# A change to a kernel

A Trainium2 kernel in raw Bass. Each change is traced through the code before it is run; then its result is given, and at the end why.

## The inputs

From the reference program:

~~~python
kernel_name = 'mk_xattn_ffn_d2_seqx_r8_c8e7ea'
~~~

The reference program's inputs, by name, type and shape:

~~~text
x: float32 [8, 128, 256]
ctx_2048: float32 [8, 128, 256]
L0_xattn_ssm_kernel: float32 [16, 256]
L0_xattn_D: float32 [16]
L0_ffn_Wr: float32 [256, 8]
L0_ffn_Wg: float32 [8, 256, 256]
L0_ffn_Wu: float32 [8, 256, 256]
L0_ffn_Wd: float32 [8, 256, 256]
L1_xattn_theta_w: float32 [64, 128]
L1_xattn_theta_b: float32 [64]
L1_xattn_phi_w: float32 [64, 128]
L1_xattn_phi_b: float32 [64]
L1_xattn_g_w: float32 [64, 128]
L1_xattn_g_b: float32 [64]
L1_xattn_ln_gamma: float32 [64, 256]
L1_xattn_ln_beta: float32 [64, 256]
L1_xattn_out_w: float32 [128, 64]
L1_xattn_out_b: float32 [128]
L1_ffn_gate_w: float32 [32, 256]
L1_ffn_w11: float32 [32, 128, 256]
L1_ffn_w33: float32 [32, 128, 256]
L1_ffn_w22: float32 [32, 256, 128]
L1_ffn_sw1: float32 [256, 256]
L1_ffn_sw2: float32 [256, 256]
L1_ffn_sw3: float32 [256, 256]
~~~

## The kernel

This version passes the check below. Parts that the changes do not touch are left out, as marked.

~~~python
from contextlib import ExitStack
import concourse.bass as bass
from concourse import mybir
P = 128
B, S, D = 8, 128, 256
TOK = B * S
KB = D // P
HALF = TOK // 2
HEADS, HD = 16, 8
PAIRS = HD * HD
KPAD = P - 1 + D + 1
UP_W = 2 * D
LAT = 64
E0, UNITS0 = 8, 16
E1, UNITS1 = 32, 34
GROUPS, GSIZE, TOPG, TOPK1 = 8, 4, 4, 6
ROUTE_SCALE = 2.5
SWIGLU_LIMIT = 7.0
EPS = 1e-5
TILES, TILE = (3, 2), (104, 112)
CHUNK = tuple(c * t for c, t in zip(TILES, TILE))
TOPK = (2, TOPK1)
EXPERTS = (E0, E1)
UPE = (2, 1)
MAXC = tuple(-(-(TOK * k // c + e) * u // 4) * 4 // u for k, e, u, c in zip(TOPK, EXPERTS, UPE, CHUNK))
# ... lines 26 to 32 stand in the diff
EARLY, INIT1 = 24, 12
TOEPS = 4
ROW = D + 4
NOWHERE = 1 << 24
LOWEST = -3.0e38
TAKEN = 9.0
PAD = -5.0
def build(nc, x_d, ctx_d, ctxr_d, filt_d, skip_d, wr_d, up0_d, down0_d, theta_d, theta_b_d, phi_d, phi_b_d, g_d, g_b_d,
          gamma_d, beta_d, outw_d, outb_d, gate_d, up1_d, down1_d, out_d, filt_s, rows_s, y0_s, y1_s):
    f32, f32r, i32 = mybir.dt.float32, mybir.dt.float32r, mybir.dt.int32
    ACT = mybir.ActivationFunctionType
    ALU = mybir.AluOpType
    AX = mybir.AxisListType
    def view(t, offset, dims):
        base = t[:]
        return bass.AP(base.tensor, base.offset + offset, [list(base.ap[0])] + [list(d) for d in dims])
    with ExitStack() as stack:
# ... lines 50 to 65 left out
        hT_hi = sb("hT_hi", [P, KB, TOK], f32r)
        hT_lo = sb("hT_lo", [P, KB, TOK], f32r)
# ... lines 68 to 70 left out
        up_raw = [sb(f"up_raw{i}", [P, UP_W]) for i in range(4)]
        down_raw = [sb(f"down_raw{i}", [P, D]) for i in range(4)]
        w_hi = [sb(f"w_hi{i}", [P, UP_W], f32r) for i in range(2)]
        w_lo = [sb(f"w_lo{i}", [P, UP_W], f32r) for i in range(2)]
# ... lines 75 to 94 left out
        before = sb("before", [P, P])
# ... lines 96 to 99 left out
        slot_i = sb("slot_i", [P, TOPK1, B], i32)
# ... lines 101 to 110 left out
        ids = sb("ids", [P, TOPK1 - BUFS, B], i32)
        experts_i = [sb(f"experts_i{i}", [1, MAXC[1]], i32) for i in range(2)]
        more_f = sb("more_f", [1, 1])
        more_i = [sb(f"more_i{i}", [1, 1], i32) for i in range(2)]
# ... lines 115 to 145 left out
        def pre_home(e):
            own, e = PRES - 4, e - PRE[1][0]
# ... lines 148 to 152 left out
        def scoped(name, shape, dt=f32):
            return scope.enter_context(nc.sbuf_tensor(name, shape, dt))
        ctxr_sb = scoped("ctxr_sb", [P, KB, B, P])
        toep = [scoped(f"toep{i}", [P, D]) for i in range(TOEPS)]
        kv = [scoped(f"kv{i}", [P, KB, B * PAIRS]) for i in range(2)]
        qT = scoped("qT", [P, HEADS, KB, B * HD])
        prod = [scoped(f"prod{i}", [P, KB * B, HD, HD]) for i in range(2)]
        scope.close()
        phT = scoped("phT", [LAT, B, D])
        gx = scoped("gx", [P, B, KB, LAT])
        prob = [scoped(f"prob{i}", [P, KB, D]) for i in range(2)]
        probT = [scoped(f"probT{i}", [P, KB, D]) for i in range(2)]
        tx = scoped("tx", [LAT, B, D])
        scope.close()
        up_copy = [scoped(f"up_copy{i}", [P, HALF]) for i in range(2)]
        silu_g = [scoped(f"silu_g{i}", [P, HALF]) for i in range(2)]
# ... lines 169 to 175 stand in the diff
        banks = stack.enter_context(nc.psum_tensor("banks", [P, 8 * 512], f32))
        bank = [banks[:, i * 512:(i + 1) * 512] for i in range(8)]
        filt_in, ctx_in, par_in, rw_in = (sem(n) for n in (
            "filt_in", "ctx_in", "par_in", "rw_in"))
        x_in = [sem(f"x_in{i}") for i in range(2)]
        ctxr_in = sem("ctxr_in")
        filt_summed, filt_out = sem("filt_summed"), sem("filt_out")
        toep_in = [sem(f"toep_in{i}") for i in range(TOEPS)]
        pool_made, dve_consts = sem("pool_made"), sem("dve_consts")
        IDENT_MADE, EMPTY_MADE, HALF_MADE, ONES_MADE, POOL_CONSTS = 2, 4, 5, 6, 7
        dve_step = sem("dve_step")
# ... lines 187 to 201 left out
        y_in_done = [[sem(f"y_in_done{k}_{i}") for i in range(4 if k else 2)] for k in range(3)]
# ... lines 203 to 206 left out
        class Ffn:
            def __init__(self, n):
                self.up_in = [sem(f"up_in{n}_{i}") for i in range(4)]
                self.down_in = [sem(f"down_in{n}_{i}") for i in range(4)]
                self.rows_in = [sem(f"rows_in{n}_{i}") for i in range(4 // UPE[n])]
                self.sent = [sem(f"sent{n}_{i}") for i in range(4 // UPE[n])]
                (self.w_hi_made, self.w_split, self.xT_turned, self.x_hi_made, self.x_split, self.up_done,
                 self.silu_made, self.hid_made, self.down_done, self.y_made, self.ticked) = (
                    sem(f"{name}{n}") for name in (
                        "w_hi_made", "w_split", "xT_turned", "x_hi_made", "x_split", "up_done", "silu_made",
                        "hid_made", "down_done", "y_made", "ticked"))
# ... lines 218 to 231 left out
        up_d, down_d, y_s = [up0_d, up1_d], [down0_d, down1_d], [y0_s, y1_s]
        MAXT = [MAXC[n] * UPE[n] // 4 for n in range(2)]
        MINT = [EXPERTS[n] * UPE[n] // 4 for n in range(2)]
        FIXED = [MINT[n] - 2 for n in range(2)]
        def step_slot(i, r, ahead):
            return (r + ahead) % 4, i + (r + ahead) // 4
        def chunk_of(n, i, r, ahead):
            t = r + ahead
            if UPE[n] == 1:
                return 4 * i + t, True, True, t % 4, i + t // 4
            return 2 * i + t // 2, t % 2 == 0, t % 2 == 1, (t // 2) % 2, i + t // 4
        def run_steps(eng, n, step):
            for i in range(FIXED[n]):
                for r in range(4):
                    step(i, r, i == 0, False)
            turns, more = load_turns(eng, n)
            with eng.Fori(FIXED[n], more + (MINT[n] - 1)) as i:
                for r in range(4):
                    step(i, r, False, False)
# ... lines 251 to 256 stand in the diff
            eng.wait_ge(table_made, n + 1)
            more = eng.value_load(more_i[n][0:1, 0:1], min_val=0, max_val=MAXT[n] - MINT[n])
            return more + MINT[n], more
        BY_DVE, LATE_ACT = (4, 5), (6, 7)
        def wait_normed(eng, k, batches):
            eng.wait_ge(normed[1], 6 * k + min(batches, 4) + max(batches - 6, 0))
            if batches > 4:
# ... lines 264 to 271 stand in the diff
            return bank[2 + par][:, 0:KB * CHUNK[1]].rearrange("p (k c) -> p k c", k=KB)
        def y_home(n, par, t):
            first = 6 * 512 if n == 0 else (4 + par) * 512
            return banks[0:TILE[n], first + t * D:first + (t + 1) * D]
        def is_pre(n, c):
            return isinstance(c, int) and PRE[n][0] <= c < PRE[n][1]
        def weights_in(f, n, kind, c, slot, filled):
            if is_pre(n, c):
                return pre_in, 32 * PRES
            skipped = 0 if isinstance(c, int) and c < PRE[n][0] else (PRE[n][1] - PRE[n][0]) // 4
            return (f.up_in, f.down_in)[kind][slot], 16 * (filled - skipped) + 16
        def up_home(n, c, slot):
            return pre_home(c)[:, 0:UP_W] if is_pre(n, c) else up_raw[slot][:]
        def down_home(n, c, slot):
            return pre_home(c)[:, UP_W:UP_W + D] if is_pre(n, c) else down_raw[slot][:]
# ... lines 287 to 296 left out
        def _(sp):
# ... lines 298 to 305 left out
            def load_toeplitz(h):
                src = bass.AP(filt_s.tensor, filt_s.offset + h * KPAD, [[1, P], [1, D]])
# ... lines 308 to 311 left out
            chunk_rows = [rows_s[ROW0[n]:ROW0[n] + MAXC[n] * CHUNK[n]] for n in range(2)]
            rows_v = [chunk_rows[n].rearrange("(c p) w -> p c w", p=TILE[n]) for n in range(2)]
            def empty_rows(n, chunk, count):
                sp.dma_start(rows_v[n][:, chunk * TILES[n]:(chunk + count) * TILES[n]],
                             empty[0:TILE[n]].unsqueeze(1).to_broadcast([TILE[n], count * TILES[n], ROW]))\
# ... lines 317 to 327 left out
            for n in range(2):
                f, upe = ffns[n], UPE[n]
                if n == 1:
# ... lines 331 to 335 left out
                    for e in range(*PRE[1]):
                        if e == PRE[1][1] - 4:
                            sp.wait_ge(ctx_added, 1)
                            sp.wait_ge(th_done, 4)
                        if e == PRE[1][1] - 2:
                            sp.wait_ge(sc_done, B)
                        sp.dma_start(pre_home(e)[:, 0:UP_W], up1_d[e]).then_inc(pre_in, 16)
                        sp.dma_start(pre_home(e)[:, UP_W:UP_W + D], down1_d[e]).then_inc(pre_in, 16)
# ... lines 344 to 348 left out
                rows = chunk_rows[n].rearrange("(c t p) w -> c p t w", t=TILES[n], p=TILE[n])
                def units(i, r, last):
                    ahead = 2 // upe
                    if isinstance(i, int):
                        c = chunk_of(n, i, r, 0)[0]
                        return c, c + ahead, c + ahead
                    if last:
                        t = r // upe
                        return ADDED[n] + t, ADDED[n] + t + ahead, MAXC[n] - PER_TURN[n] + t + ahead
                    c = chunk_of(n, i, r, 0)[0]
                    code = sp.value_load(experts_i[n][0:1, bass.ds(c - FIXED_CHUNKS[n], 1)], min_val=0,
                                         max_val=MAXC[n] * EXPERTS[n] ** 2 - 1)
                    return code % EXPERTS[n], (code // EXPERTS[n]) % EXPERTS[n], code // EXPERTS[n] ** 2
                def of_unit(w, e, part):
                    if isinstance(e, int):
                        return w[n][e * upe + part]
                    return w[n][bass.ds(e * upe + part, 1)].squeeze(0)
                def rows_of(c):
                    return rows[c] if isinstance(c, int) else rows[bass.ds(c, 1)].squeeze(0)
                def load(dst, src, done):
                    sp.dma_start(dst, src).then_inc(done, 16)
                for r in range(2):
                    if r < 2 // upe:
                        wait_sent(r)
                        load(rowbuf[r][0:TILE[n], 0:TILES[n]], rows_of(r), f.rows_in[r])
                    if not is_pre(n, r):
                        load(up_raw[r][:], of_unit(up_d, r // upe, r % upe), f.up_in[r])
                held = [None]
                def step(i, r, first, last):
                    s = 4 * i + r
                    if r % upe == 0:
                        held[0] = units(i, r, last)
                    here, later, region = held[0]
                    own, own_later = (upe == 1 and is_pre(n, s + t) for t in (0, 2))
                    down_src = None if own else of_unit(down_d, here, r % upe)
                    if first and not own:
# ... lines 385 to 387 left out
                    if not (last and r >= 2):
                        c, first_unit, _, cslot, _ = chunk_of(n, i, r, 2)
                        slot, _ = step_slot(i, r, 2)
                        up_src, rows_src = None if own_later else of_unit(up_d, later, r % upe), rows_of(region)
                        if not first:
                            sp.wait_ge(f.w_split, s - 1)
                        elif r >= 2:
                            sp.wait_ge(f.w_split, r - 1)
                            if upe == 1:
                                sp.wait_ge(f.x_split, r - 1)
                            else:
                                sp.wait_ge(f.x_split, 1)
                        if first and first_unit:
                            wait_sent(c)
                        if first_unit:
                            load(rowbuf[cslot][0:TILE[n], 0:TILES[n]], rows_src, f.rows_in[cslot])
                        if not own_later:
                            load(up_raw[slot][:], up_src, f.up_in[slot])
                    if not first and not own:
                        sp.wait_ge(f.down_done, s - 3)
                        load(down_raw[r][:], down_src, f.down_in[r])
                def load_y(k):
# ... lines 410 to 413 left out
                    for i in range(parts):
                        sp.dma_start(y_in[k][:, w * i:w * i + w],
                                     y_s[n][k * TOK + w * i * P:k * TOK + (w * i + w) * P]
                                     .rearrange("(b p) d -> p b d", p=P)).then_inc(y_in_done[k % 3][i], 16)
                per_turn = 4 // upe
                early = TOPK[n] - per_turn
                turns = run_steps(sp, n, step)
                if early:
                    for slot in range(per_turn):
                        sp.wait_ge(f.sent[slot], 16 * TILES[n] * (turns - 1))
                    for k in range(early):
                        load_y(k)
                for slot in range(per_turn):
                    sp.wait_ge(f.sent[slot], 16 * TILES[n] * turns)
                    load_y(early + slot)
# ... lines 429 to 434 left out
        def _(pool):
# ... lines 436 to 441 left out
            nc.gpsimd.memset(empty[:, D + 1:D + 2].bitcast(i32), NOWHERE).then_inc(pool_made, 1)
            nc.gpsimd.memset(minus_half[:], -0.5).then_inc(pool_made, 1)
            def power(k):
                for g in range(2):
                    bs = slice(4 * g, 4 * g + 4)
# ... lines 447 to 471 left out
            for n in range(2):
                c, first, last, add = CHUNK[n], ADDED[n], MAXC[n] - PER_TURN[n], EXPERTS[n] - PER_TURN[n]
                for table, step, base, base_last in ((main_row[n], c, 0, last * c),
                                                     (jump_row[n], -c, (first - 1) * c, (first - 1 - last) * c)):
# ... lines 476 to 480 left out
            nc.gpsimd.iota(staged[:, :, :, D + 1].bitcast(i32), pattern=[[P, B], [TOK, BUFS]], base=0,
# ... lines 482 to 486 left out
            for n in range(2):
                f = ffns[n]
                if n == 1:
                    for u in range(2):
                        pool.wait_ge(s_w_hi, u + 1)
                        nc.gpsimd.tensor_tensor(w_lo[u][:], up_raw[u][:], w_hi[u][:].bitcast(f32), ALU.subtract)\
# ... lines 493 to 508 left out
                    .then_inc(nth_made, 1)
                pool.wait_ge(rows_init, 16 * (HEADS // 2 - 1 + (EARLY, MAXC[1])[n] // INIT1))
                for k in range(TOPK[n]):
                    pool.wait_ge(slots_made, n * TOPK[0] + k + 1)
                    for b in range(B):
                        if k == 0:
                            pool.wait_ge(h_staged, n * B + b + 1)
                        nc.gpsimd.indirect_dma_start(
                            out=rows_s, out_offset=bass.IndirectOffsetOnAxis(ap=slot_i[:, k, b:b + 1], axis=0),
                            in_=staged[:, b, k % BUFS, :], in_offset=None).then_inc(rows_sent[k], 16)
                def send(i, r, ahead):
# ... lines 520 to 526 stand in the diff
                    if not isinstance(c, int) or c == fixed:
                        nc.gpsimd.tensor_tensor(tick[:], ident[0:1, 0:1], ident[0:1, 0:1], ALU.mult)\
# ... lines 529 to 542 stand in the diff
                    pool.wait_ge(ctx_in, 16)
                    nc.gpsimd.tensor_tensor(x_sb[:], x_sb[:], ctx_sb[:], ALU.add).then_inc(ctx_added, 1)
                    def power2(g):
                        pool.wait_ge(var2_ready, g + 1)
                        bs = slice(4 * g, 4 * g + 4)
                        nc.gpsimd.tensor_tensor(rstd2[:, bs], veps2[:, bs], minus_half[0:LAT].to_broadcast([LAT, 4]),
                                                ALU.pow).then_inc(rstd2_ready, 1)
                    def gamma(c):
                        pool.wait_ge(z_made, 2 * c + 2)
                        chunk = tx[:, 2 * c:2 * c + 2]
                        nc.gpsimd.tensor_tensor(chunk, chunk, gamma_sb[:].unsqueeze(1).to_broadcast([LAT, 2, D]),
# ... lines 554 to 566 left out
        def _(act):
# ... lines 568 to 575 left out
            def normalise_group(k, g):
                act.wait_ge(shift_ready, 2 * k + g + 1)
                for b in (LATE_ACT if g else range(4)):
                    nc.scalar.activation(h_sb[:, b], x_sb[:, b], ACT.Identity, bias=shift[:, b:b + 1],
                                         scale=rstd[:, b:b + 1]).then_inc(normed[1], 1)
            def load_table(func, place):
                nc.scalar.activation(idle[:, place:place + 1], ident[0:1, 0:1], func)
# ... lines 583 to 585 left out
            for n, w in enumerate((wr_sb, gate_sb)):
                nc.scalar.activation(rw[n][:, :, 0:EXPERTS[n]], w[:], ACT.Copy).then_inc(rw_hi_made, 1)
            act.wait_ge(pool_made, IDENT_MADE)
            for c in range(4):
                act.wait_ge(att_turned, c + 1)
                for blk in range(KB):
                    src = bank[c][:].rearrange("p (b k h i) -> p k b h i", b=2, k=KB, i=HD)[:, blk]
                    dst = qT[:, :, blk].rearrange("p h (b i) -> p b h i", i=HD)[:, 2 * c:2 * c + 2]
                    last = nc.scalar.activation(dst, src, ACT.Copy)
                last.then_inc(q_copied, 1)
            for n in range(2):
                f, ne = ffns[n], EXPERTS[n]
                load_table((ACT.Exp, ACT.Sigmoid)[n], 2 * n)
                if n == 1:
                    act.wait_ge(s_up_in, 64)
                    for u in range(2):
                        nc.scalar.activation(w_hi[u][:], up_raw[u][:], ACT.Copy).then_inc(s_w_hi, 1)
                for c in range(4):
# ... lines 604 to 607 left out
                    nc.scalar.activation(hT_hi[:, k, half * HALF:(half + 1) * HALF], bank[c][:], ACT.Copy)\
                        .then_inc(hT_hi_made, 1)
                for c in range(2):
                    act.wait_ge(lgT_done, 2 * n + c + 1)
                    nc.scalar.activation(up_copy[c][0:2 * ne, :], bank[4 + c][0:2 * ne, :], ACT.Copy)\
# ... lines 613 to 619 left out
                def shared_silu(q):
# ... lines 621 to 623 left out
                    nc.scalar.activation(silu_g[q % 2][:], bank[4][:], ACT.Silu).then_inc(s_silu, 1)
                    act.wait_ge(s_u_done, q + 1)
                    nc.scalar.activation(up_copy[q % 2][:], bank[5][:], ACT.Copy).then_inc(s_u_copied, 1)
                for b in range(B):
# ... lines 628 to 630 left out
                    nc.scalar.activation(staged[:, b, 0:copies, 0:D],
                                         h_sb[:, b].unsqueeze(1).to_broadcast([P, copies, D]), ACT.Copy)\
                        .then_inc(h_staged, 1)
                if n == 0:
                    load_table(ACT.Silu, 1)
                if n == 1:
                    shared_silu(2)
                    shared_silu(3)
                    for c in range(4):
                        act.wait_ge(s_down, 4)
                        half, k = c % 2, c // 2
                        nc.scalar.activation(yT[:, k, half * HALF:(half + 1) * HALF], bank[c][:], ACT.Copy)\
                            .then_inc(yT_copied, 1)
                def high_parts(i, r, ahead):
                    c, first_unit, _, cslot, _ = chunk_of(n, i, r, ahead)
# ... lines 646 to 657 stand in the diff
                        return
                    act.wait_ge(f.down_done, 4 * i + r + ahead + 1)
# ... lines 660 to 680 stand in the diff
                for c in range(4):
                    act.wait_ge(th_done, c + 1)
                    nc.scalar.activation(thT[0:LAT, 2 * c:2 * c + 2].rearrange("p b t -> p (b t)"), bank[c][0:LAT, :],
                                         ACT.Identity, bias=theta_b[:]).then_inc(th_copied, 1)
                normalise_group(2, 0)
                normalise_group(2, 1)
                for c in range(4):
                    act.wait_ge(ph_done, c + 1)
                    nc.scalar.activation(phT[:, 2 * c:2 * c + 2].rearrange("p b t -> p (b t)"), bank[4 + c][0:LAT, :],
                                         ACT.Identity, bias=phi_b[:]).then_inc(ph_copied, 1)
                def exps(b):
# ... lines 692 to 699 left out
                def copy_pT(b):
# ... lines 701 to 703 left out
                    nc.scalar.activation(probT[b % 2][:].rearrange("p k t -> p (k t)"), bank[6 + b % 2][:], ACT.Copy)\
                        .then_inc(pT_copied, 1)
                def copy_tx(b):
                    act.wait_ge(tx_done, b + 1)
                    nc.scalar.activation(tx[:, b], bank[2 + b % 2][0:LAT, 0:D], ACT.Copy).then_inc(tx_copied, 1)
                def spread_out(g):
                    act.wait_ge(shift_made, g + 1)
                    for b in range(4 * g, 4 * g + 4):
                        nc.scalar.activation(tx[:, b], tx[:, b], ACT.Identity, scale=rstd2[:, b:b + 1],
# ... lines 713 to 731 left out
        def _(dve):
# ... lines 733 to 745 left out
            def variances(k, g):
# ... lines 747 to 749 left out
                bs = slice(4 * g, 4 * g + 4)
                nc.vector.tensor_scalar(veps[:, bs], mv[:, bs, 1], EPS, None, ALU.add).then_inc(var_ready, 1)
            def shifts1(k, g):
                bs = slice(4 * g, 4 * g + 4)
# ... lines 754 to 756 left out
            def norm_step(k, q):
# ... lines 758 to 761 left out
                elif q == 3:
                    variances(k, 1)
                    shifts1(k, 1)
                    for b in BY_DVE:
                        nc.vector.tensor_scalar(h_sb[:, b, :], x_sb[:, b, :], mv[:, b, 0:1], rstd[:, b:b + 1],
                                                ALU.subtract, ALU.mult).then_inc(normed[0], 1)
            def split_rows(n, c):
                dve.wait_ge(hT_hi_made, 4 * n + c + 1)
                half, k = c // 2, c % 2
                cols = slice(half * HALF, (half + 1) * HALF)
                nc.vector.tensor_tensor(hT_lo[:, k, cols], bank[c][:], hT_hi[:, k, cols].bitcast(f32),
                                        ALU.subtract).then_inc(hT_lo_made, 1)
            def add_banks(turned, wait, first_bank, added=0):
                for c in range(4):
                    dve.wait_ge(turned, wait + c)
# ... lines 777 to 795 left out
            for n, w in enumerate((wr_sb, gate_sb)):
                dve.wait_ge(rw_hi_made, n + 1)
                e = EXPERTS[n]
                nc.vector.tensor_tensor(rw[n][:, :, e:2 * e], w[:], rw[n][:, :, 0:e].bitcast(f32), ALU.subtract)\
# ... lines 800 to 824 left out
            for n in range(2):
                f, upe = ffns[n], UPE[n]
# ... lines 827 to 829 left out
                if n == 0:
# ... lines 831 to 837 left out
                    nc.vector.tensor_tensor(ex[:], logit[:, :, 0:E0], top8[:, :, 0:1].to_broadcast([P, B, E0]),
                                            ALU.subtract).then_inc(act_gate_in, 1)
# ... lines 840 to 854 left out
                else:
# ... lines 856 to 875 left out
                    for bh in range(2):
                        bs = slice(4 * bh, 4 * bh + 4)
# ... lines 878 to 906 left out
                link(nc.vector.tensor_scalar(ch, have, float(CHUNK[n]), None, ALU.is_gt))
                for more in range(2, -(-TOK // CHUNK[n])):
                    link(nc.vector.scalar_tensor_tensor(out=ch, in0=have, scalar=float(more * CHUNK[n]), in1=ch,
# ... lines 910 to 913 left out
                link(nc.vector.scalar_tensor_tensor(out=jump[:, 0:ne], in0=before_e, scalar=float(CHUNK[n]),
                                                    in1=jump_row[n][:], op0=ALU.mult, op1=ALU.add))
                link(nc.vector.scalar_tensor_tensor(out=sf, in0=within, scalar=float(CHUNK[n]),
# ... lines 917 to 921 left out
                def chunk_table():
                    ahead, per_turn, added = 2 // UPE[n], PER_TURN[n], float(ADDED[n])
                    count = MAXC[n] - FIXED_CHUNKS[n]
                    no = chunk_no[:, FIXED_CHUNKS[n]:MAXC[n] + ahead]
                    expert, extra, tail = (t[:, 0:count + ahead] for t in (expert_f, extra_f, is_last))
                    ends, over = ends_f[:, 0:ne], past[:, 0:count + ahead, 0:ne]
                    link(nc.vector.tensor_scalar(ends, ce[0:1], added, None, ALU.add))
                    link(nc.vector.tensor_tensor(over, ends.unsqueeze(1).to_broadcast([1, count + ahead, ne]),
                                                 no.unsqueeze(2).to_broadcast([1, count + ahead, ne]), ALU.is_le))
# ... lines 931 to 941 left out
                    link(nc.vector.scalar_tensor_tensor(out=extra, in0=no, scalar=last_f[:], in1=expert,
                                                        op0=ALU.subtract, op1=ALU.subtract))
# ... lines 944 to 950 left out
                    link(nc.vector.scalar_tensor_tensor(out=extra[:, ahead:], in0=extra[:, ahead:], scalar=float(ne),
                                                        in1=expert[:, ahead:], op0=ALU.mult, op1=ALU.add))
                    link(nc.vector.scalar_tensor_tensor(out=experts_i[n][:, 0:count], in0=extra[:, ahead:],
# ... lines 954 to 956 left out
                def shared_hid(q):
# ... lines 958 to 960 left out
                    nc.vector.tensor_tensor(hid[q % 2][:], silu_g[q % 2][:], up_copy[q % 2][:], ALU.mult)\
                        .then_inc(s_hid, 1)
                for k in range(TOPK[n]):
# ... lines 964 to 970 left out
                    if k >= BUFS:
                        dve.wait_ge(rows_sent[k - BUFS], 16 * B * (2 if k - BUFS < TOPK[0] else 1))
                        link(nc.vector.tensor_copy(staged[:, :, k - BUFS, D + 1].bitcast(i32), ids[:, k - BUFS]))
                    for values, buf in ((sf, pick[0]), (g[:], pick[1])):
                        pk = buf[:, :, 0:ne]
                        link(nc.vector.scalar_tensor_tensor(out=pk, in0=nth[:, :, 0:ne], scalar=float(k + 1),
                                                            in1=values, op0=ALU.is_equal, op1=ALU.mult))
                        if values is sf:
                            link(nc.vector.tensor_reduce(slot_k[:], pk, AX.X, ALU.add))
                            link(nc.vector.tensor_scalar(slot_i[:, k, :], slot_k[:], float(ROW0[n]), None,
                                                         ALU.add))
                        else:
                            nc.vector.tensor_reduce(staged[:, :, k % BUFS, D], pk, AX.X, ALU.add).then_inc(slots_made, 1)
                if n == 1:
                    add_banks(y_turned, 1, 4)
                def low_parts(i, r, ahead):
# ... lines 987 to 1025 stand in the diff
                for k in range(TOPK[n]):
                    parts = PARTS[n][k]
                    w = B // parts
                    for i in range(parts):
                        dve.wait_ge(y_in_done[k % 3][i], y_loaded(n, k, i))
                        if k:
                            of_before = PARTS[n][k - 1]
                            dve.wait_ge(y_in_used, used(n, k - 1) + i * of_before // parts + 1)
                        part = x_sb[:, w * i:w * i + w]
                        nc.vector.tensor_tensor(part, part, y_in[k][:, w * i:w * i + w], ALU.add)\
                            .then_inc(x_added if k == last_k else y_in_used, 1)
# ... lines 1037 to 1067 left out
                def spread_rows(g):
                    bs = slice(4 * g, 4 * g + 4)
                    dve.wait_ge(mean_done, g + 1)
                    link(nc.vector.tensor_copy(mean_all[:, bs], bank[1][0:LAT, 16 * g:16 * g + 4]))
                    link(nc.vector.tensor_tensor(dev[:, bs], mv2[:, bs, 0], mean_all[:, bs], ALU.subtract))
                    link(nc.vector.tensor_tensor(dev[:, bs], dev[:, bs], dev[:, bs], ALU.mult))
                    nc.vector.tensor_tensor(spread[:, bs], dev[:, bs], mv2[:, bs, 1], ALU.add).then_inc(dev_in, 1)
                def variance(g):
                    bs = slice(4 * g, 4 * g + 4)
# ... lines 1077 to 1079 left out
                def shifts(g):
                    bs = slice(4 * g, 4 * g + 4)
# ... lines 1082 to 1127 left out
        def _(pe):
# ... lines 1129 to 1158 left out
            def three_passes(out, w, xs, start, stop):
                (wh, wl), (xh, xl) = w, xs
                nc.tensor.matmul(out, wh, xh, start=start, stop=False)
                nc.tensor.matmul(out, wh, xl, start=False, stop=False)
                return nc.tensor.matmul(out, wl, xh, start=False, stop=stop)
            for n in range(2):
                f, ne, upe = ffns[n], EXPERTS[n], UPE[n]
# ... lines 1166 to 1174 left out
                for half in range(2):
                    pe.wait_ge(hT_lo_made, 4 * n + 2 * half + 2)
                    cols = slice(half * HALF, (half + 1) * HALF)
                    for k in range(KB):
                        for x in (hT_hi, hT_lo):
                            last = nc.tensor.matmul(bank[4 + half][0:2 * ne, :], rw[n][:, k], x[:, k, cols],
                                                    start=(k == 0 and x is hT_hi), stop=(k == KB - 1 and x is hT_lo))
# ... lines 1182 to 1188 left out
                def shared_up(q):
                    u, half = q // 2, q % 2
                    pe.wait_ge(s_w_split, u + 1)
                    cols = slice(half * HALF, (half + 1) * HALF)
                    for m, done in enumerate((s_g_done, s_u_done)):
                        if q:
                            pe.wait_ge((s_silu, s_u_copied)[m], q)
                        for k in range(KB):
                            wc = slice((m * KB + k) * P, (m * KB + k + 1) * P)
                            last = three_passes(bank[4 + m][:], (w_hi[u][:, wc], w_lo[u][:, wc]),
                                                (hT_hi[:, k, cols], hT_lo[:, k, cols]), k == 0, k == KB - 1)
                        last.then_inc(done, 1)
                def shared_down(q):
                    u, half = q // 2, q % 2
                    pe.wait_ge(s_hid, q + 1)
                    for k in range(KB):
                        last = nc.tensor.matmul(bank[2 * k + half][:], down_raw[u][:, k * P:(k + 1) * P],
                                                hid[q % 2][:], start=(u == 0), stop=(u == 1))
# ... lines 1207 to 1234 left out
                def turn_rows(i, r, ahead):
                    c, first_unit, _, slot, filled = chunk_of(n, i, r, ahead)
                    if not first_unit:
                        return
                    pe.wait_ge(f.rows_in[slot], 16 * filled + 16)
                    for t in range(TILES[n]):
                        for k in range(KB):
                            last = nc.tensor.transpose(turned(n, slot % 2)[:, k, t * TILE[n]:(t + 1) * TILE[n]],
                                                       rowbuf[slot][0:TILE[n], t, k * P:(k + 1) * P],
                                                       ident[0:TILE[n], 0:TILE[n]])
                    last.then_inc(f.xT_turned, 1)
                def up(i, r, first):
                    s = 4 * i + r
# ... lines 1248 to 1263 stand in the diff
                    c, first_unit, last_unit, cslot, _ = chunk_of(n, i, r, ahead)
                    slot, filled = step_slot(i, r, ahead)
                    pe.wait_ge(f.hid_made, s + 1)
                    pe.wait_ge(*weights_in(f, n, 1, c, slot, filled))
                    back = (1, 2)[n]
                    if first_unit and not (isinstance(c, int) and c < back):
# ... lines 1270 to 1294 stand in the diff
                pe.wait_ge(ctx_in, 16)
                pe.wait_ge(f.hid_made, 4 * turns)
                for c in range(4):
                    nc.tensor.matmul(bank[c][0:LAT, :], theta_sb[:],
                                     ctx_sb[:, 2 * c:2 * c + 2].rearrange("p b t -> p (b t)"), start=True, stop=True)\
                        .then_inc(th_done, 1)
                for c in range(4):
                    if c == 0:
                        pe.wait_ge(x_added, X_FFN0)
                    wait_normed(pe, 2, 2 * c + 2)
# ... lines 1305 to 1376 left out
def kernel(x, ctx_2048, L0_xattn_ssm_kernel, L0_xattn_D, L0_ffn_Wr, L0_ffn_Wg, L0_ffn_Wu, L0_ffn_Wd,
# ... lines 1378 to 1390 left out
    up0 = np.concatenate([by_hidden(halves(wg)), by_hidden(halves(wu))], axis=2)
# ... lines 1392 to 1399 left out
    arrays = {
# ... lines 1401 to 1408 left out
        "gate": arr(np.asarray(L1_ffn_gate_w).T), "up1": arr(np.concatenate([gate1, up1], axis=2)),
# ... lines 1410 to 1416 left out
    scratch = [nc.dram_tensor(name, shape, f32, kind="Internal").ap() for name, shape in (
        ("filt_s", (HEADS, KPAD)), ("rows_s", (ROW0[1] + MAXC[1] * CHUNK[1], ROW)),
# ... lines 1419 to 1422 left out
~~~

## The check

Each version is built for the chip and then run in the instruction-level simulator with its race detector on. The run must end, and the outputs must be finite and agree with the reference within bounds. A version can fail by a data race, a semaphore race, a deadlock, NaN or inf, wrong values, a read of memory that it has not written, or a refusal by the build. The simulator fills memory that was never written with NaN and refuses most reads of bytes that still belong to an earlier tile.

## Change 1, to the kernel above

~~~diff
--- before.py
+++ after.py
@@ -26,7 +26,7 @@
 ROW0 = (0, MAXC[0] * CHUNK[0])
 PER_TURN = tuple(4 // u for u in UPE)
 ADDED = tuple(e - t for e, t in zip(EXPERTS, PER_TURN))
-PRE = ((0, 0), (11, 23))
+PRE = ((0, 0), (10, 22))
 PRES = PRE[1][1] - PRE[1][0]
 FIXED_CHUNKS = tuple(a - t for a, t in zip(ADDED, PER_TURN))
 BUFS = 3
@@ -169,7 +169,7 @@
         hid = [scoped(f"hid{i}", [P, HALF]) for i in range(2)]
         rowbuf = [scoped(f"rowbuf{i}", [P, TILES[i // 2], ROW]) for i in range(4)]
         meta = [scoped(f"meta{i}", [P, TILES[i // 2], 2]) for i in range(4)]
-        place = [scoped(f"place{i}", [P, TILES[i // 2]], i32) for i in range(4)]
+        place = [scoped(f"place{i}", [P, TILES[i // 2], 2]) for i in range(4)]
         xT_hi = [scoped(f"xT_hi{i}", [P, KB * CHUNK[0]], f32r) for i in range(2)]
         xT_lo = [scoped(f"xT_lo{i}", [P, KB * CHUNK[0]], f32r) for i in range(2)]
         y_sb = [scoped(f"y_sb{i}", [P, TILES[i // 2], D]) for i in range(4)]
@@ -251,6 +251,9 @@
             for r in range(4):
                 step(more + (MINT[n] - 1), r, False, True)
             return turns
+        BEHIND, HOMES = (1, 2), (2, 4)
+        def early(i):
+            return isinstance(i, int) and i < 2
         def is_zero(count):
             return isinstance(count, int) and count == 0
         def load_turns(eng, n):
@@ -264,8 +267,22 @@
                 eng.wait_ge(normed[0], 2 * k + min(batches - 4, 2))
         def gate_up(n, r):
             if n == 0:
-                return bank[2 * r], bank[2 * r + 1]
-            return bank[r][:, 0:CHUNK[1]], bank[r][:, CHUNK[1]:2 * CHUNK[1]]
+                return bank[2 * (r % 2)], bank[2 * (r % 2) + 1]
+            home = bank[(0, 1, 6, 7)[r]]
+            return home[:, 0:CHUNK[1]], home[:, CHUNK[1]:2 * CHUNK[1]]
+        def split_weights(n, r):
+            if n == 0 or r < 2:
+                return w_hi[r % 2][:], w_lo[r % 2][:]
+            cols = slice((r - 2) * UP_W, (r - 1) * UP_W)
+            return hT_hi[:, 0, cols], hT_lo[:, 0, cols]
+        def split_x(n, slot):
+            if n == 0 or slot < 2:
+                return xT_hi[slot % 2][:, 0:KB * CHUNK[n]], xT_lo[slot % 2][:, 0:KB * CHUNK[n]]
+            cols = slice((slot - 2) * HALF, (slot - 2) * HALF + KB * CHUNK[1])
+            return hT_hi[:, 1, cols], hT_lo[:, 1, cols]
+        def of_slot(buf, n, r):
+            first = 0 if n == 0 else r // 2 * CHUNK[1]
+            return buf[r % 2][:, first:first + CHUNK[n]]
         def turned(n, par):
             if n == 0:
                 return banks[:, 4 * 512:6 * 512].rearrange("p (k c) -> p k c", k=KB)[:, :, 0:CHUNK[0]]
@@ -520,7 +537,7 @@
                     c, _, last_unit, slot, _ = chunk_of(n, i, r, ahead)
                     if not last_unit:
                         return
-                    fixed = 4 * FIXED[n] // UPE[n] - 2
+                    fixed = 4 * FIXED[n] // UPE[n] - (2, 1 + BEHIND[1])[n]
                     if not isinstance(c, int):
                         pool.wait_ge(f.ticked, c)
                     pool.wait_ge(f.y_made, c + 1)
@@ -529,14 +546,15 @@
                             .then_inc(f.ticked, fixed + 1 if isinstance(c, int) else 1)
                     for t in range(TILES[n]):
                         nc.gpsimd.indirect_dma_start(
-                            out=y_s[n], out_offset=bass.IndirectOffsetOnAxis(ap=place[slot][0:TILE[n], t:t + 1], axis=0),
+                            out=y_s[n], out_offset=bass.IndirectOffsetOnAxis(ap=place[slot][0:TILE[n], t, 1:2].bitcast(i32), axis=0),
                             in_=y_sb[slot][0:TILE[n], t, :], in_offset=None, bounds_check=TOPK[n] * TOK - 1,
                             oob_is_err=False).then_inc(f.sent[slot], 16)
                 def step(i, r, first, last):
-                    if not (first and r == 0):
-                        send(i, r, -1)
+                    if not (first and r < BEHIND[n]):
+                        send(i, r, -BEHIND[n])
                 turns = run_steps(pool, n, step)
-                send(turns, 0, -1)
+                for back in range(BEHIND[n], 0, -1):
+                    send(turns, 0, -back)
                 if n == 0:
                     power(2)
                     wait_normed(pool, 2, B)
@@ -646,12 +664,12 @@
                     if first_unit:
                         act.wait_ge(f.xT_turned, c + 1)
                         par = cslot % 2
-                        nc.scalar.activation(xT_hi[par][:, 0:KB * CHUNK[n]].rearrange("p (k c) -> p k c", k=KB),
+                        nc.scalar.activation(split_x(n, cslot)[0].rearrange("p (k c) -> p k c", k=KB),
                                              turned(n, par), ACT.Copy)\
                             .then_inc(f.x_hi_made, 1)
                     slot, filled = step_slot(i, r, ahead)
                     act.wait_ge(*weights_in(f, n, 0, c, slot, filled))
-                    nc.scalar.activation(w_hi[slot % 2][:], up_home(n, c, slot), ACT.Copy).then_inc(f.w_hi_made, 1)
+                    nc.scalar.activation(split_weights(n, slot)[0], up_home(n, c, slot), ACT.Copy).then_inc(f.w_hi_made, 1)
                 def take_y(i, r, ahead):
                     c, _, last_unit, slot, _ = chunk_of(n, i, r, ahead)
                     if not last_unit:
@@ -660,21 +678,28 @@
                     for t in range(TILES[n]):
                         last = nc.scalar.activation(y_sb[slot][0:TILE[n], t],
                                                     y_home(n, slot % 2, t),
-                                                    ACT.Copy, scale=meta[slot][0:TILE[n], t, 0:1])
+                                                    ACT.Copy, scale=place[slot][0:TILE[n], t, 0:1])
                     last.then_inc(f.y_made, 1)
                 high_parts(0, 0, 0)
                 high_parts(0, 1, 0)
+                def silu(i, r):
+                    act.wait_ge(f.up_done, 4 * i + r + 1)
+                    nc.scalar.activation(of_slot(silu_g, n, r), gate_up(n, r)[0][:, 0:CHUNK[n]], ACT.Silu)\
+                        .then_inc(f.silu_made, 1)
                 def step(i, r, first, last):
-                    s = 4 * i + r
-                    act.wait_ge(f.up_done, s + 1)
-                    nc.scalar.activation(silu_g[r % 2][:, 0:CHUNK[n]], gate_up(n, r % 2)[0][:, 0:CHUNK[n]], ACT.Silu)\
-                        .then_inc(f.silu_made, 1)
-                    if not (last and r >= 2):
+                    rows_first = n == 1 and not early(i)
+                    if rows_first and not (last and r >= 2):
                         high_parts(i, r, 2)
-                    if not (first and r == 0):
+                    silu(i, r)
+                    if n == 1 and not (first and r < BEHIND[n]):
+                        take_y(i, r, -BEHIND[n])
+                    if not rows_first and not (last and r >= 2):
+                        high_parts(i, r, 2)
+                    if n == 0 and not (first and r == 0):
                         take_y(i, r, -1)
                 turns = run_steps(act, n, step)
-                take_y(turns, 0, -1)
+                for back in range(BEHIND[n], 0, -1):
+                    take_y(turns, 0, -back)
                 if n == 1:
                     continue
                 act.wait_ge(par_in, 160)
@@ -987,39 +1012,41 @@
                     c, first_unit, _, cslot, _ = chunk_of(n, i, r, ahead)
                     if first_unit:
                         dve.wait_ge(f.x_hi_made, c + 1)
-                        par = cslot % 2
                         if not (isinstance(c, int) and c < 4 // upe):
-                            dve.wait_ge(f.y_made, c - 4 // upe + 1)
+                            dve.wait_ge(f.hid_made, 4 * i + r + ahead - 4 + upe)
                         nc.vector.tensor_copy(meta[cslot][0:TILE[n], 0:TILES[n]],
                                               rowbuf[cslot][0:TILE[n], 0:TILES[n], D:D + 2])
-                        cols = slice(0, KB * CHUNK[n])
-                        nc.vector.tensor_tensor(xT_lo[par][:, cols].rearrange("p (k c) -> p k c", k=KB), turned(n, par),
-                                                xT_hi[par][:, cols].bitcast(f32).rearrange("p (k c) -> p k c", k=KB),
+                        high, low = split_x(n, cslot)
+                        nc.vector.tensor_tensor(low.rearrange("p (k c) -> p k c", k=KB), turned(n, cslot % 2),
+                                                high.bitcast(f32).rearrange("p (k c) -> p k c", k=KB),
                                                 ALU.subtract).then_inc(f.x_split, 1)
                     slot, _ = step_slot(i, r, ahead)
                     dve.wait_ge(f.w_hi_made, 4 * i + r + ahead + 1)
-                    nc.vector.tensor_tensor(w_lo[slot % 2][:], up_home(n, c, slot), w_hi[slot % 2][:].bitcast(f32),
-                                            ALU.subtract).then_inc(f.w_split, 1)
+                    high, low = split_weights(n, slot)
+                    nc.vector.tensor_tensor(low, up_home(n, c, slot), high.bitcast(f32), ALU.subtract)\
+                        .then_inc(f.w_split, 1)
                 low_parts(0, 0, 0)
                 low_parts(0, 1, 0)
                 def step(i, r, first, last):
                     s = 4 * i + r
                     _, _, last_unit, cslot, filled = chunk_of(n, i, r, 0)
+                    rows_first = n == 1 and not early(i)
+                    if rows_first and not (last and r >= 2):
+                        low_parts(i, r, 2)
                     dve.wait_ge(f.silu_made, s + 1)
                     if last_unit:
                         if not is_zero(filled):
                             dve.wait_ge(f.sent[cslot], 16 * TILES[n] * filled)
-                        nc.vector.tensor_copy(place[cslot][0:TILE[n], 0:TILES[n]],
-                                              meta[cslot][0:TILE[n], 0:TILES[n], 1].bitcast(i32))
-                    up_v, sg = gate_up(n, r % 2)[1][:, 0:CHUNK[n]], silu_g[r % 2][:, 0:CHUNK[n]]
-                    out = hid[r % 2][:, 0:CHUNK[n]]
+                        nc.vector.tensor_copy(place[cslot][0:TILE[n], 0:TILES[n]], meta[cslot][0:TILE[n], 0:TILES[n]])
+                    up_v, sg = gate_up(n, r)[1][:, 0:CHUNK[n]], of_slot(silu_g, n, r)
+                    out = of_slot(hid, n, r)
                     if n == 0:
                         ins = nc.vector.scalar_tensor_tensor(out=out, in0=sg, scalar=SWIGLU_LIMIT, in1=up_v,
                                                              op0=ALU.min, op1=ALU.mult)
                     else:
                         ins = nc.vector.tensor_tensor(out, sg, up_v, ALU.mult)
                     ins.then_inc(f.hid_made, 1)
-                    if not (last and r >= 2):
+                    if not rows_first and not (last and r >= 2):
                         low_parts(i, r, 2)
                 turns = run_steps(dve, n, step)
                 last_k = TOPK[n] - 1
@@ -1248,16 +1275,15 @@
                     c, _, _, cslot, _ = chunk_of(n, i, r, 0)
                     pe.wait_ge(f.w_split, s + 1)
                     pe.wait_ge(f.x_split, c + 1)
-                    if not (first and r < 2):
-                        pe.wait_ge(f.hid_made, s - 1)
-                    par = cslot % 2
+                    if not (first and r < HOMES[n]):
+                        pe.wait_ge(f.hid_made, s - HOMES[n] + 1)
+                    (wh, wl), (xh, xl) = split_weights(n, r), split_x(n, cslot)
                     for m in range(2):
                         for k in range(KB):
                             wc = slice((m * KB + k) * P, (m * KB + k + 1) * P)
-                            last = three_passes(gate_up(n, r % 2)[m][:, 0:CHUNK[n]],
-                                                (w_hi[r % 2][:, wc], w_lo[r % 2][:, wc]),
-                                                (xT_hi[par][:, k * CHUNK[n]:(k + 1) * CHUNK[n]],
-                                                 xT_lo[par][:, k * CHUNK[n]:(k + 1) * CHUNK[n]]), k == 0, k == KB - 1)
+                            xc = slice(k * CHUNK[n], (k + 1) * CHUNK[n])
+                            last = three_passes(gate_up(n, r)[m][:, 0:CHUNK[n]], (wh[:, wc], wl[:, wc]),
+                                                (xh[:, xc], xl[:, xc]), k == 0, k == KB - 1)
                     last.then_inc(f.up_done, 1)
                 def down(i, r, ahead):
                     s = 4 * i + r + ahead
@@ -1270,25 +1296,34 @@
                         pe.wait_ge(f.y_made, c - back + 1)
                     for t in range(TILES[n]):
                         last = nc.tensor.matmul(y_home(n, cslot % 2, t),
-                                                hid[slot % 2][:, t * TILE[n]:(t + 1) * TILE[n]], down_home(n, c, slot),
+                                                of_slot(hid, n, slot)[:, t * TILE[n]:(t + 1) * TILE[n]],
+                                                down_home(n, c, slot),
                                                 start=first_unit and t % 2 == 0, stop=last_unit and t in (1, TILES[n] - 1),
                                                 skip_group_check=True)
                     last.then_inc(f.down_done, 1)
                 turn_rows(0, 0, 0)
                 if upe == 1:
                     turn_rows(0, 1, 0)
+                def turn_later(i, r):
+                    c, first_unit, _, _, _ = chunk_of(n, i, r, 2)
+                    back = (1, 2)[n]
+                    if first_unit and not (isinstance(c, int) and c < back):
+                        pe.wait_ge(f.x_split, c - back + 1)
+                    turn_rows(i, r, 2)
                 def step(i, r, first, last):
+                    rows_first = n == 1 and not early(i)
+                    if rows_first and not (last and r >= 2):
+                        turn_later(i, r)
                     up(i, r, first)
-                    if not (last and r >= 2):
-                        c, first_unit, _, _, _ = chunk_of(n, i, r, 2)
-                        back = (1, 2)[n]
-                        if first_unit and not (isinstance(c, int) and c < back):
-                            pe.wait_ge(f.x_split, c - back + 1)
-                        turn_rows(i, r, 2)
-                    if not (first and r == 0):
+                    if n == 1 and not (first and r < BEHIND[n]):
+                        down(i, r, -BEHIND[n])
+                    if not rows_first and not (last and r >= 2):
+                        turn_later(i, r)
+                    if n == 0 and not (first and r == 0):
                         down(i, r, -1)
                 turns = run_steps(pe, n, step)
-                down(turns, 0, -1)
+                for back in range(BEHIND[n], 0, -1):
+                    down(turns, 0, -back)
                 if n == 1:
                     continue
                 pe.wait_ge(par_in, 160)
~~~

### Trace

1. Hunks in order.
- `PRE[1]` moves from (11, 23) to (10, 22).
- `place` becomes f32 `[P, TILES, 2]`.
- New names: `BEHIND = (1, 2)`, `HOMES = (2, 4)` and `early`.
- For n=1, `gate_up` uses banks 0, 1, 6, 7. `split_weights` and `split_x` put slots 2 and 3 in `hT_hi`/`hT_lo`. `of_slot` halves `silu_g` and `hid`.
- Pool: `fixed`, the offset AP and the send distance.
- ACT: homes, the scale from `place`, and step order.
- DVE: the meta wait on `y_made` becomes one on `hid_made`; homes and order change.
- PE: the `hid_made` distance, homes, order, and `down` two units behind.

2. Constants. CHUNK = (312, 224), MAXC = (14, 60), MINT = (4, 8), FIXED = (2, 6). Layer 1 therefore has units 0..23 with Python integers, then a dynamic loop.

3. Does the PRE shift keep the load counts? Units 10..21 take each slot three times. Unit 22 has slot 2 and filled 5, so `16 * (filled - skipped) + 16` is 16*(5-3)+16 = 48. Slot 2 was loaded for units 2, 6 and 22, which is 48. Unit 24 on slot 0 gives 64, for loads 0, 4, 8, 24. With `down` two behind, the dynamic i=6, r=0 handles unit 22 as a register, where `is_pre` is false. Unit 22 now really is outside PRE, so the shift is needed and sufficient.

4. Tick on Pool. `fixed` for n=1 is 24-3 = 21. The last integer send is at s=23, c=21, and it raises `ticked` by 22. The next c is 4*6-2 = 22 and waits for 22. Each later send adds 1. For n=0, 4-2 = 2 as before. `chunk_of` with t=-2 gives slot 2 and i-1, which is right. The tail sends -2 and then -1, so every unit goes once.

5. `place`. Both sides of the new `tensor_copy` are f32, and the earlier `rowbuf` to `meta` copy already carried the id bits as f32. The offset operand `place[slot][0:TILE[n], t, 1:2].bitcast(i32)` is [TILE, 1], 4-byte aligned. Who may still read `place[cslot]` when DVE overwrites it? DVE waits `f.sent[cslot]` for 16*TILES*filled, and those sends follow `y_made`, which follows the ACT read. The first ACT read waits `down_done`, which follows `hid_made`, which follows the copy on DVE.

6. Is the removed `y_made` wait missed by `meta`? Only the DVE copy into `place` reads `meta` now. For n=1, c=s+2, the wait is `hid_made` s-1, covering unit s-2, which used that slot. For n=0 at s=2, c=2, the wait is 2: units 0 and 1, so chunk 0 is copied. In both, the awaited `hid` is earlier in DVE's program, so no self-deadlock arises.

7. Sizes. `hT_hi[:, 0, cols]` is 512 wide in 1024; `hT_hi[:, 1, cols]` reaches 512+448 = 960. `of_slot` reaches 448 of 512. A gate and up pair fills 448 of 512 fp32 in one bank, inside the one-bank limit that the Trainium skill's PSUM page states. The gate accumulation group has ended before the up group's start clears the bank's bits. All `hT` pieces are f32r, and DVE bitcasts the high part to f32 as it did before.

8. Could `hT` be overwritten while the layer's own logits or `shared_up` read it? The first ACT write is `high_parts(0, 0, 2)` after `silu(0, 0)`, which waits `up_done` 1. PE issues that `up` after both older readers, and the TensorE page says matmuls complete in program order. DVE's `hT_lo` write waits `w_hi_made` 3 or `x_hi_made` 3, behind the same point. DVE's own `split_rows` reads preceded `hT_lo_made`. Closed.

9. Banks 6 and 7 hold turned shared output read by `add_banks(y_turned, 1, 4)`. PE `up(0, 2)` waits `f.w_split` 3, made by DVE after that call. `turned` stays in banks 2 and 3, `y_home` in 4 and 5, so the four `gate_up` banks are disjoint from both.

10. Reuse at a middle step s=12 (rows first).
- ACT `high_parts` fills unit 14 over unit 10. ACT has passed `silu(11)`, hence `up_done` 12, so `up(10)` is over. DVE's low write follows `w_hi_made` 15.
- PE `up(12)` writes bank 0 over unit 8 and waits `hid_made` 12-4+1 = 9. That covers unit 8's up read, and its gate read came earlier.
- `silu_g` of unit 12 over 8 follows `up_done` 13, behind that wait.
- `hid` of 12 over 8: `down(8)` is at PE step 10, before `up(12)`, whose completion leads through `silu_made` to DVE.
- `turn_later` writes bank 2 over unit 12 and waits `x_split` 13, so DVE has read it, after ACT.

11. Can the new order lock? At s=12 PE's turn needs rows 14. SP loads them at its step 12 after `w_split` 11, which is unit 10, split at DVE step 8. `up(12)` needs unit 12's split, made at DVE step 10. `down(10)` needs `hid` of 10 and `y_made` 9, made by `take_y(8)` at ACT step 10. ACT's `take_y(10)` needs `down(10)`, which follows `up(12)`, needing nothing later from ACT. SP's `down_done` 9 is PE step 10. DVE's place needs chunk 8 sent, at Pool step 10. Every dependency points backwards.

12. First and last trips. For n=1 the four first `up` calls skip `hid_made`; banks 6 and 7 are fresh by step 9, and banks 0 and 1 serve the first two calls as before. For r<2, `down`, `take_y` and `send` are skipped together on all engines. Steps 7 to 8 change only order: early step 7 has already produced parts of unit 9, and step 8 begins unit 10. In the last turn r>=2 skips the look-ahead alike, and tails drain -2 then -1. For n=0 the helpers reduce to the old homes and distances.

13. `early` is also a local name in SP's function, but SP's printed step does not call the function of that name. ACT, DVE and PE show no such local.

14. `y_in` is declared in lines left out. `load_y` starts while the last turn still uses `hT`, so an overlap there cannot be excluded from print; no printed line shows one.

15. Forecast. No fault was found. The riskiest access is the new use of `hT_hi`/`hT_lo` as split homes. Against the earlier readers `up_done` 1 closes it, and between units `silu` and `up_done` do. The remaining doubt is unseen aliasing. A pass is the likely outcome.

Verdict before the run: it passes the check (chance of passing: 77 in 100).

### Result

The version passed the check. It also gave the right result on a Trainium2 chip.

## Why change 1 passed

A near version failed with a data race:

~~~text
RaceCondition: Single-core race (core 0)
WRITE(meta0) without proper synchronization with prior op READ(meta0) which is DVE instruction #170, but this WRITE is only synchronized with DVE instructions through #169.
Prior Instruction I-2577 : DVE TensorCopy wait:S[silu_made0]>=2 out=[dt.float32@place0_set:[[6, 104], [1, 6]]] in=[dt.float32@meta0_set:[[6, 104], [1, 6]]] 
Current Instruction I-2584 : DVE TensorCopy wait:S[x_hi_made0]>=3 out=[dt.float32@meta0_set:[[6, 104], [1, 6]]] in=[dt.float32@rowbuf0_set+256:[[780, 104], [260, 3], [1, 2]]] 
~~~

From that version to this one:

~~~diff
--- before.py
+++ after.py
@@ -27,5 +27,5 @@
 PER_TURN = tuple(4 // u for u in UPE)
 ADDED = tuple(e - t for e, t in zip(EXPERTS, PER_TURN))
-PRE = ((0, 0), (11, 23))
+PRE = ((0, 0), (10, 22))
 PRES = PRE[1][1] - PRE[1][0]
 FIXED_CHUNKS = tuple(a - t for a, t in zip(ADDED, PER_TURN))
@@ -1013,9 +1013,10 @@
                     if first_unit:
                         dve.wait_ge(f.x_hi_made, c + 1)
-                        par = cslot % 2
+                        if not (isinstance(c, int) and c < 4 // upe):
+                            dve.wait_ge(f.hid_made, 4 * i + r + ahead - 4 + upe)
                         nc.vector.tensor_copy(meta[cslot][0:TILE[n], 0:TILES[n]],
                                               rowbuf[cslot][0:TILE[n], 0:TILES[n], D:D + 2])
                         high, low = split_x(n, cslot)
-                        nc.vector.tensor_tensor(low.rearrange("p (k c) -> p k c", k=KB), turned(n, par),
+                        nc.vector.tensor_tensor(low.rearrange("p (k c) -> p k c", k=KB), turned(n, cslot % 2),
                                                 high.bitcast(f32).rearrange("p (k c) -> p k c", k=KB),
                                                 ALU.subtract).then_inc(f.x_split, 1)
~~~

The easiest place to break was `meta`. The change moves ACT's scale read to `place` and drops the DVE wait on `f.y_made`. In the kernel before the change that wait protected `meta` from the refill, because `y_made` follows `down_done`, which follows `hid_made`. Yet DVE itself still reads `meta`, in the copy into `place`.

This version waits instead with `dve.wait_ge(f.hid_made, 4 * i + r + ahead - 4 + upe)`. For n=0, chunk 2 refills slot 0 at i=0, r=2, ahead=2, so the value is 2. That is the `hid` of unit 1, which DVE issues right after copying chunk 0's `meta0`. For n=1 the value is s-1, which covers unit s-2, the slot's last user.

The near version had no such wait. Its message names that pair: I-2577 (`silu_made0>=2`) reads `meta0` as DVE instruction #170, and I-2584, waiting only for `x_hi_made0>=3`, writes it while ordered through #169 only.

The rule comes from the message: program order on DVE does not count as synchronisation. The Trainium skill's VectorE page states the related read-after-write case, not this write-after-read one. No chip run of the near version is shown.

The trace in hindsight. Step 6 decided it: the new `hid_made` wait, recounted as 2 for n=0 and s-1 for n=1, covers the last `meta` read. Step 6 does not say why DVE must wait on itself; the message supplies that. One clause of step 11 is false but harmless: at s=12 unit 12 lies in `PRE[1]`, so `own` is true and SP makes no `down_done` wait there. Step 8 (`PE issues that `up` after both older readers`) and step 9 rested partly on left-out lines: the call sites of `shared_up` and `split_rows`, and the body of `add_banks`. The result removes those doubts and step 14's about `y_in` for the simulated run; the chip run gave the right values.

To carry over. When a wait on a buffer's consumer on another engine is dropped because that consumer moved, check which reads of the buffer remain, the refilling engine's own included, and recount the new wait against the last one.
